# A change to a kernel

A Trainium2 kernel in raw Bass. Each change is traced through the code before it is run; then its result is given, and at the end why.

## The inputs

The reference program's inputs, by name, type and shape:

~~~text
x: float32 [100000, 128]
src: int32 [50000]
dst: int32 [50000]
edge_weight: float32 [50000]
L0_gnn_weight: float32 [128, 128]
L0_gnn_bias: float32 [128]
L1_gnn_W: float32 [8, 128, 128]
L1_gnn_b: float32 [8, 128]
L2_gnn_W_self: float32 [128, 128]
L2_gnn_b_self: float32 [128]
L2_gnn_W_nb: float32 [128, 128]
L2_gnn_b_nb: float32 [128]
L2_gnn_gamma: float32 [128]
L2_gnn_beta: float32 [128]
L3_gnn_W_self: float32 [128, 128]
L3_gnn_b_self: float32 [128]
L3_gnn_W_neigh: float32 [128, 128]
L3_gnn_b_neigh: float32 [128]
~~~

## The kernel

This version passes the check below. Parts that the changes do not touch are left out, as marked.

~~~python
from contextlib import ExitStack, contextmanager
import concourse.bass as bass
from concourse import mybir
F32 = mybir.dt.float32
I32 = mybir.dt.int32
BF16 = mybir.dt.bfloat16
F16 = mybir.dt.float16
ALU = mybir.AluOpType
ACT = mybir.ActivationFunctionType
AX = mybir.AxisListType
P = 128
D = 128
GROUP = 256
BLOCK = 512
PER = BLOCK // P
RING = 8
SLOTS = 4
BIG = 1.0e30
HALF_SCALE = 2048.0
# ... lines 20 to 25 stand in the diff
        self.NB = -(-(n_nodes + GROUP) // (BLOCK * SLOTS)) * SLOTS
        self.NP = self.NB * BLOCK
        self.NG = self.NP // GROUP
        self.NC = -(-n_edges // (P * RING)) * RING
        self.EP = self.NC * P
        self.KEY_PAD = self.NP - GROUP
        self.RB = self.NC // 4
        self.SP = 125
        self.SW = n_edges // self.SP
# ... lines 35 to 40 stand in the diff
    def __init__(self, nc, ctx, d):
        def sb(name, shape, dt):
            return ctx.enter_context(nc.sbuf_tensor(name, shape, dt))
        self.bank = [ctx.enter_context(nc.psum_tensor(f"bank{i}", [P, 512], F32)) for i in range(8)]
        self.iota_free = sb("iota_free", [P, 512], F32)
        self.iota_half = sb("iota_half", [P, 1024], F16)
        self.iota_part = sb("iota_part", [P, 1], F32)
        self.group_base = sb("group_base", [P, d.NG], F32)
        self.ident = sb("ident", [P, P], F32)
        self.before = sb("before", [P, P], F16)
# ... lines 51 to 56 left out
        self.key_dst = sb("key_dst", [P, d.NC], F32)
        self.ev = sb("ev", [P, d.NC], F32)
        self.row_src = sb("row_src", [P, d.NC], I32)
        self.row_dst = sb("row_dst", [P, d.NC], I32)
        self.w_in = sb("w_in", [P, d.NC], F32)
        self.w_alpha = sb("w_alpha", [P, d.NC], F32)
        self.w_mean = sb("w_mean", [P, d.NC], F32)
        self.w_gcn = sb("w_gcn", [P, d.NC], F32)
        self.records = sb("records", [P, d.NC, 4], F32)
        self.s_key = sb("s_key", [P, d.NC], F32)
        self.s_row = sb("s_row", [P, d.NC], I32)
        self.s_ev = sb("s_ev", [P, d.NC], F32)
# ... lines 69 to 74 stand in the diff
        self.w2n = sb("w2n", [P, D], F32)
        self.w3s = sb("w3s", [P, D], F32)
        self.w3n = sb("w3n", [P, D], F32)
# ... lines 78 to 84 left out
def semaphores(nc):
    taken = []
    def take(name):
        taken.append(nc.alloc_semaphore(name))
        return taken[-1]
    yield take
    nc.clear_and_free_semaphores(taken)
    nc.all_engine_barrier()
def chain(engine, semaphore):
    count = [0]
    def link(instruction):
        count[0] += 1
        instruction.then_inc(semaphore, 1)
        engine.wait_ge(semaphore, count[0])
    return link
# ... lines 100 to 109 left out
def phase_constants(nc, d, m):
    with ExitStack() as ctx:
        take = ctx.enter_context(semaphores(nc))
# ... lines 113 to 116 left out
        block = ctx.enter_context(nc.Block())
        @block.gpsimd
        def _(pool):
            nc.gpsimd.iota(iota_i[:], pattern=[[1, 1024]], base=0, channel_multiplier=0).then_inc(iotas, 1)
            nc.gpsimd.iota(part_i[:], pattern=[[0, 1]], base=0, channel_multiplier=1).then_inc(iotas, 1)
        @block.vector
        def _(dve):
            link = chain(dve, done)
            dve.wait_ge(iotas, 2)
            nc.vector.tensor_copy(m.iota_half[:], iota_i[:])
            nc.vector.tensor_copy(m.iota_part[:], part_i[:])
# ... lines 128 to 133 stand in the diff
            nc.vector.tensor_scalar(m.group_base[:], m.iota_free[:, 0:d.NG], float(GROUP), None, ALU.mult)
            nc.vector.tensor_scalar(m.ident[:], m.iota_free[:, 0:P], m.iota_part[:], None, ALU.is_equal)
            nc.vector.tensor_scalar(m.before[:], m.iota_free[:, 0:P], m.iota_part[:], None, ALU.is_gt)
def phase_weights(nc, d, m, a):
    with ExitStack() as ctx:
        take = ctx.enter_context(semaphores(nc))
        def sb(name, shape, dt):
            return ctx.enter_context(nc.sbuf_tensor(name, shape, dt))
# ... lines 142 to 151 left out
        step = take("weights_step")
        block = ctx.enter_context(nc.Block())
# ... lines 154 to 158 left out
        def _(sp):
            for tile, source in singles:
                sp.dma_start(tile[:], source).then_inc(loaded, 16)
            sp.dma_start(rel[:], a["L1_gnn_W"].rearrange("r i o -> i r o")).then_inc(loaded, 16)
            for k in range(3):
                sp.dma_start(rel_b[k:k + 1, :, :], a["L1_gnn_b"].unsqueeze(0)).then_inc(loaded, 16)
                for i, name in enumerate(biases):
                    sp.dma_start(bias[k:k + 1, i, :], a[name].unsqueeze(0)).then_inc(loaded, 16)
            sp.dma_start(m.gamma[:, 0, :], a["L2_gnn_gamma"].partition_broadcast(P)).then_inc(loaded, 16)
            sp.dma_start(m.beta[:, 0, :], a["L2_gnn_beta"].partition_broadcast(P)).then_inc(loaded, 16)
        @block.vector
        def _(dve):
# ... lines 171 to 197 left out
def phase_edges(nc, d, m, a):
    with ExitStack() as ctx:
        take = ctx.enter_context(semaphores(nc))
# ... lines 201 to 203 left out
        rows_f = [ctx.enter_context(nc.sbuf_tensor(f"rowsf_{n}", [P, 4, P], F32)) for n in names[:2]]
# ... lines 205 to 207 left out
        as_float = take("rows_as_float")
        turned = take("rows_turned")
        copied = take("rows_copied")
        masked = take("rows_masked")
        block = ctx.enter_context(nc.Block())
        pieces = rows_pieces(d)
        @block.sync
        def _(sp):
            sp.wait_ge(filled, 1)
            for n, tile in zip(names, rows):
                for k, p0, np_, e0, w in pieces:
                    sp.dma_start(tile[p0:p0 + np_, k, 0:w],
                                 a[n][e0:e0 + (np_ - 1) * P + w].rearrange("(p w) -> p w", w=w)).then_inc(loaded, 16)
        @block.vector
        def _(dve):
# ... lines 223 to 240 left out
        def _(pe):
            pe.wait_ge(as_float, 1)
            for i, tile in enumerate((rows_f[0], rows_f[1], rows[2])):
                for k in range(4):
                    last = nc.tensor.transpose(m.bank[i][:, k * d.RB:(k + 1) * d.RB], tile[0:d.RB, k, :],
                                               m.ident[0:d.RB, 0:d.RB])
            last.then_inc(turned, 1)
def phase_segments(nc, d, m, a, weights_dram):
    SP, SW = d.SP, d.SW
    with ExitStack() as ctx:
        take = ctx.enter_context(semaphores(nc))
        def sb(name, shape, dt=F32):
            return ctx.enter_context(nc.sbuf_tensor(name, shape, dt))
        def sem(name):
            return take(name)
        dst_i, prev_i, next_i = (sb(n, [SP, SW], I32) for n in ("sg_dst", "sg_prev", "sg_next"))
        ev = sb("sg_ev", [SP, SW])
        same_prev, same_next, ends = sb("same_prev", [SP, SW]), sb("same_next", [SP, SW]), sb("seg_ends", [SP, SW])
# ... lines 259 to 267 left out
        filled, loaded, step = sem("sg_filled"), sem("sg_loaded"), sem("sg_step")
        col_ready, row_done, row_ready, col_done = sem("sg_col_ready"), sem("sg_row_done"), sem("sg_row_ready"), sem("sg_col_done")
        shifted, expd, rooted, stored = sem("sg_shifted"), sem("sg_exp"), sem("sg_rooted"), sem("sg_stored")
        w_ready, reloaded, turned = sem("sg_w_ready"), sem("sg_reloaded"), sem("sg_turned")
        deg_ready = sem("sg_deg_ready")
        block = ctx.enter_context(nc.Block())
# ... lines 274 to 295 left out
        def _(dve):
# ... lines 297 to 313 left out
            def scan(k, out, data0, data1, op0, op1, row0, start, backwards):
# ... lines 315 to 319 left out
                first = 0 if backwards else 1
# ... lines 321 to 350 left out
        def _(act):
            act.wait_ge(shifted, 1)
            nc.scalar.activation(alpha[:], ex[:], ACT.Exp).then_inc(expd, 1)
            act.wait_ge(deg_ready, 1)
            nc.scalar.activation(rsq[:], work2[:], ACT.Sqrt).then_inc(rooted, 1)
        @block.tensor
        def _(pe):
# ... lines 358 to 372 left out
            last.then_inc(turned, 1)
def phase_histogram(nc, d, m, norm_dram, sorts):
    with ExitStack() as ctx:
        take = ctx.enter_context(semaphores(nc))
        def sb(name, shape, dt):
            return ctx.enter_context(nc.sbuf_tensor(name, shape, dt))
        def sem(name):
            return take(name)
# ... lines 381 to 387 left out
        incl = sb("incl", [P, 2, d.NG], F32)
        incl_i = sb("incl_i", [P, 2, d.NG], I32)
# ... lines 390 to 395 stand in the diff
        block = ctx.enter_context(nc.Block())
        def hist_ap(k):
            return hist[k // 4][0:d.TH, (k % 4) * P:(k % 4 + 1) * P]
        @block.vector
        def _(dve):
            link = chain(dve, step)
            with dve.Fori(0, d.NC // U) as i:
                for u in range(U):
# ... lines 404 to 409 left out
                    nc.vector.tensor_scalar(oh_dst[:, s, :], m.iota_half[:, 0:d.NG], sorts.dst_group[:, col], None, ALU.is_equal).then_inc(built, 1)
# ... lines 411 to 414 left out
            link(nc.vector.memset(zeros[:], 0.0))
            for k in range(2):
# ... lines 417 to 422 stand in the diff
            nc.vector.tensor_scalar(incl_i[:], incl_i[:], 7, None, ALU.arith_shift_right)
            nc.vector.tensor_scalar(start_i[:, 0, :], start_i[:, 0, :], 7, None, ALU.arith_shift_right)
# ... lines 425 to 432 left out
        def _(act):
            act.wait_ge(at_least_one, 1)
            nc.scalar.activation(deg_r[:], deg[:], ACT.Sqrt).then_inc(rooted, 1)
        @block.tensor
        def _(pe):
            pe.sem_inc(used, 2)
# ... lines 439 to 456 left out
        def _(sp):
            sp.wait_ge(table_ready, 1)
            sp.dma_start(norm_dram.rearrange("(k r l) o -> r k (l o)", k=d.KH, l=P), deg_r[:]).then_inc(stored, 16)
            sp.wait_ge(stored, 16)
class Sorts:
    def __init__(self, nc, ctx, d):
        def sb(name, shape, dt=F32):
            return ctx.enter_context(nc.sbuf_tensor(name, shape, dt))
# ... lines 465 to 470 left out
        self.cut = sb("cut_i", [P, 5, d.NC], I32)
def phase_digits(nc, d, m, s):
    with ExitStack() as ctx:
        take = ctx.enter_context(semaphores(nc))
        step = take("digits_step")
        block = ctx.enter_context(nc.Block())
        @block.vector
        def _(dve):
            link = chain(dve, step)
            for k, key in enumerate((m.key_src, m.key_src, m.key_src, m.key_dst)):
                last = nc.vector.tensor_copy(s.cut[:, k, :], key[:])
            link(last)
            nc.vector.tensor_scalar(s.cut[:, 0, :], s.cut[:, 0, :], 7, None, ALU.arith_shift_right)
            nc.vector.tensor_scalar(s.cut[:, 1, :], s.cut[:, 1, :], 127, None, ALU.bitwise_and)
            nc.vector.tensor_scalar(s.cut[:, 2, :], s.cut[:, 2, :], 8, None, ALU.arith_shift_right)
            link(nc.vector.tensor_scalar(s.cut[:, 3, :], s.cut[:, 3, :], 8, None, ALU.arith_shift_right))
            for k, out in enumerate((s.src_tile, s.src_node, s.src_group, s.dst_group)):
                nc.vector.tensor_copy(out[:], s.cut[:, k, :])
            nc.vector.tensor_copy(m.records[:, :, 0], m.row_dst[:])
            nc.vector.tensor_copy(m.records[:, :, 1], m.key_src[:])
            nc.vector.tensor_copy(m.records[:, :, 2], m.ev[:])
            nc.vector.tensor_copy(m.records[:, :, 3], m.ev[:])
def phase_rank(nc, d, m, s, norm_dram):
    with ExitStack() as ctx:
        take = ctx.enter_context(semaphores(nc))
        def sb(name, shape, dt):
            return ctx.enter_context(nc.sbuf_tensor(name, shape, dt))
        def sem(name):
            return take(name)
        one_hot = sb("rank_hot", [P, 4, d.NG], F16)
        unused = sb("rank_unused", [P, 4, d.NG], BF16)
        index = sb("norm_index", [P, RING], I32)
# ... lines 503 to 505 left out
        index_staged = sem("norm_index_staged")
        past_wait = sem("norm_past_wait")
        gathered = [sem(f"norm_gathered{u}") for u in range(RING)]
        counted, copied, step = sem("rank_counted"), sem("norm_copied"), sem("rank_step")
        block = ctx.enter_context(nc.Block())
        @block.vector
        def _(dve):
# ... lines 513 to 559 left out
        def _(pe):
            def chunk(c, slot):
                pe.wait_ge(hot_built, c + 1)
                wait_from(pe, counted, c)
                wait_from(pe, read, c - 3)
                nc.tensor.matmul(m.bank[slot][:, 0:d.NG], m.before[:], one_hot[:, slot, :], start=True, stop=False)
                nc.tensor.matmul(m.bank[slot][:, 0:d.NG], m.ones_half[:], s.earlier[:, slot, :], start=False,
                                 stop=True).then_inc(ranked, 1)
            for c in range(4):
                chunk(c, c)
            with pe.Fori(1, d.NC // 4) as i:
                for u in range(4):
                    chunk(i * 4 + u, u)
        @block.gpsimd
        def _(pool):
            with pool.Fori(0, d.NC // RING) as i:
                nc.gpsimd.tensor_copy(index[:], m.row_src[:, bass.ds(i * RING, RING)]).then_inc(index_staged, 1)
                pool.wait_ge(index_staged, i + 1)
                pool.sem_inc(past_wait, 1)
                for u in range(RING):
                    nc.gpsimd.indirect_dma_start(
                        out=norms[:, u:u + 1], out_offset=None, in_=norm_dram,
                        in_offset=bass.IndirectOffsetOnAxis(ap=index[:, u:u + 1], axis=0)).then_inc(gathered[u], 16)
                for u in range(RING):
                    pool.wait_ge(gathered[u], (i + 1) * 16)
                nc.gpsimd.tensor_copy(norm_out[:, bass.ds(i * RING, RING)], norms[:]).then_inc(copied, 1)
                pool.wait_ge(copied, i + 1)
                pool.sem_inc(past_wait, 1)
def phase_scatter(nc, d, m, s, sorted_dram):
    with ExitStack() as ctx:
        take = ctx.enter_context(semaphores(nc))
        def sb(name, shape, dt):
            return ctx.enter_context(nc.sbuf_tensor(name, shape, dt))
        def sem(name):
            return take(name)
        index = sb("place_index", [P, 2, RING], I32)
# ... lines 596 to 598 left out
        staged, past_wait = sem("record_staged"), sem("record_past_wait")
        scattered = [[sem(f"scattered{h}_{u}") for u in range(RING)] for h in range(2)]
        all_done, loaded, step = sem("scatter_done"), sem("sorted_loaded"), sem("sorted_step")
        block = ctx.enter_context(nc.Block())
        rounds = d.NC // RING
        @block.gpsimd
        def _(pool):
# ... lines 606 to 629 left out
            pool.sem_inc(all_done, 1)
        @block.sync
        def _(sp):
            sp.wait_ge(all_done, 1)
            sp.dma_start(back[:], sorted_dram.rearrange("(p c) f -> p c f", c=d.NC)).then_inc(loaded, 16)
        @block.vector
        def _(dve):
            link = chain(dve, step)
            dve.wait_ge(loaded, 16)
            nc.vector.tensor_copy(m.s_row[:], back[:, :, 0])
            nc.vector.tensor_copy(m.s_key[:], back[:, :, 1])
            link(nc.vector.tensor_copy(m.s_ev[:], back[:, :, 2]))
            link(nc.vector.tensor_copy(m.s_ev_parts[:, :, 0], m.s_ev[:]))
# ... lines 643 to 648 stand in the diff
        self.k = k + (u - lag) // SLOTS
        self.u = (u - lag) % SLOTS
        self.b = self.k * SLOTS + self.u
        self.pair = self.u % 2
def over_blocks(engine, d, lags, body):
    def known(step):
        def at(lag):
            here = At(step // SLOTS, step % SLOTS, lag)
            return here if 0 <= here.b < d.NB else None
        body(at)
    for step in range(2 * SLOTS):
        known(step)
    with engine.Fori(2, d.NB // SLOTS - 1) as k:
        for u in range(SLOTS):
            body(lambda lag: At(k, u, lag))
    for step in range(d.NB - SLOTS, d.NB + lags):
        known(step)
# ... lines 666 to 672 stand in the diff
    unscale = 1.0 / HALF_SCALE if n_sums == 2 else 1.0
    n_parts = 4 if kind == REL else n_sums
# ... lines 675 to 677 left out
    scale_lag = root_lag + 1
    norm_lag = scale_lag + 1
    out_lag = norm_lag + 1
    with ExitStack() as ctx:
        take = ctx.enter_context(semaphores(nc))
        def sb(name, shape, dt=F32):
            return ctx.enter_context(nc.sbuf_tensor(f"{kind}_{name}", shape, dt))
        def sem(name):
            return take(f"{kind}_{name}")
        index = sb("index", [P, RING], I32)
        raw = sb("raw", [P, RING, D])
# ... lines 689 to 694 stand in the diff
        y = sb("y", [P, SLOTS, PER, D])
        out = sb("out", [P, SLOTS, PER, D])
# ... lines 697 to 718 left out
            shift_u = sb("shift_u", [P, SLOTS, PER])
            stats_u = sb("stats_u", [P, SLOTS, PER, 6])
# ... lines 721 to 726 stand in the diff
        hot_built, pairs_done = sem("hot_built"), sem("pairs_done")
        x_loaded = [sem(f"x_loaded{u}") for u in range(SLOTS)]
        stored = [sem(f"stored{u}") for u in range(SLOTS)]
        agg_summed, agg_copied = sem("agg_summed"), sem("agg_copied")
        x_turned, xt_copied = sem("x_turned"), sem("xt_copied")
        y_ready, summed = sem("y_ready"), sem("summed")
        x_used = sem("x_used") if att else summed
        stats_done, moments_done, rooted, inverted, scaled, normed = (sem(n) for n in (
            "stats_done", "moments_done", "rooted", "inverted", "scaled", "normed"))
        zeroed, step = sem("zeroed"), sem("step")
        if att:
            own_copied, agg_rooted, mean_ready, u_rooted = sem("own_copied"), sem("agg_rooted"), sem("mean_ready"), sem("u_rooted")
            k_step, var_ready, var_rooted, k_ready, t_ready, t_scaled = (sem(n) for n in (
                "k_step", "var_ready", "var_rooted", "k_ready", "t_ready", "t_scaled"))
        agg_ps = m.bank[0:2]
# ... lines 742 to 744 left out
        ev_ps = m.bank[6:8]
        norm_ps = m.bank[7]
        block = ctx.enter_context(nc.Block())
        def slot(c):
            return bass.ds(c % RING, 1)
        def part(c, k):
            return parts[:, bass.ds(c % RING * n_parts + k, 1), :].rearrange("p s f -> p (s f)")
        def flat(ap):
# ... lines 753 to 783 stand in the diff
                here = at(0)
                if here:
                    wait_from(sp, x_used, here.b - SLOTS + 1)
# ... lines 787 to 795 left out
                if here:
                    sp.wait_ge(normed, here.b + 1)
                    if isinstance(here.b, int) and (here.b + 1) * BLOCK > rows_out:
                        p = (rows_out - here.b * BLOCK) // PER
                        sp.dma_start(x_out[here.b * BLOCK:rows_out, :].rearrange("(p j) f -> p (j f)", j=PER),
                                     flat(out[0:p, here.u, :, :])).then_inc(stored[here.u], 16)
                    else:
                        sp.dma_start(x_out[bass.ds(here.b * BLOCK, BLOCK), :].rearrange("(p j) f -> p (j f)", j=PER),
                                     flat(out[:, here.u, :, :])).then_inc(stored[here.u], 16)
            over_blocks(sp, d, out_lag, body)
            for u in range(SLOTS):
                sp.wait_ge(stored[u], 16 * (d.NB // SLOTS))
        @block.scalar
        def _(act):
# ... lines 810 to 812 left out
            def high(c, g):
                act.wait_ge(raw_ready, c + 1)
# ... lines 815 to 824 stand in the diff
                        with act.While(lambda: act.snap(chunk) < act.snap(end[here.u * 2 + h])):
                            act.reg_add(chunk, chunk, 1)
                            high(act.snap(chunk), here.b * 2 + h)
                here = at(1)
                if here:
# ... lines 830 to 834 left out
                    act.wait_ge(agg_summed, here.b + 1)
# ... lines 836 to 840 left out
                    nc.scalar.activation(agg[:, q, :], agg_ps[q][:], ACT.Copy, scale=unscale).then_inc(agg_copied, 1)
# ... lines 842 to 857 left out
                if here and att:
                    act.wait_ge(mean_ready, here.b + 1)
                    nc.scalar.activation(u_norm[:, here.u, :], mean_sq[:, here.u, :], ACT.Sqrt, scale=float(D)).then_inc(u_rooted, 1)
# ... lines 861 to 865 left out
                if here:
                    act.wait_ge(scaled, here.b + 1)
                    wait_from(act, stored[here.u], here.k * 16)
                    for j in range(PER):
# ... lines 870 to 876 stand in the diff
            end = [dve.alloc_register(f"{kind}_dve_end{i}") for i in range(2 * SLOTS)]
            dve.reg_mov(chunk, 0)
            if kind == REL:
                nc.vector.memset(parts[:, 3:RING * n_parts:n_parts, :], 0.0).then_inc(zeroed, 1)
                dve.wait_ge(zeroed, 1)
            def low(c, between=lambda half: None):
                rows = raw[:, slot(c), :].rearrange("p s f -> p (s f)")
                dve.wait_ge(hi_done, c + 1)
                if n_sums == 2:
                    nc.vector.scalar_tensor_tensor(part(c, 1), rows, weight[:, bass.ds(c, 1)], part(c, 0), ALU.mult,
                                                   ALU.subtract).then_inc(raw_free, 1)
# ... lines 888 to 891 left out
                nc.vector.scalar_tensor_tensor(left, rows, weight[:, bass.ds(c, 1)], part(c, 0), ALU.mult,
                                               ALU.subtract).then_inc(raw_free, 1)
# ... lines 894 to 896 left out
                dve.wait_ge(raw_free, c + 1 + RING)
# ... lines 898 to 900 left out
                nc.vector.tensor_tensor(part(c, 2), left, part(c, 1), ALU.subtract).then_inc(low_done, 1)
            def one_hot(c, g, half):
                to = slice(half * (GROUP // 2), (half + 1) * (GROUP // 2))
# ... lines 904 to 914 stand in the diff
                    dve.wait_ge(x_loaded[here.u], (here.k + 1) * 16)
                    if kind == ATT:
                        dve.wait_ge(agg_rooted, here.b + 1)
                        dve.wait_ge(own_copied, here.b + 1)
                        nc.vector.tensor_scalar(inv[:, here.u, :], agg_norm[:, here.u, :], NORM_EPS, None, ALU.add).then_inc(step, 1)
                        nc.vector.tensor_tensor(flat(xb[:, here.u, :, :]), flat(x[:, here.u, :, :]), flat(m.beta[:]), ALU.add).then_inc(x_used, 1)
                        dve.wait_ge(step, here.b * 5 + 1)
                        nc.vector.reciprocal(inv[:, here.u, :], inv[:, here.u, :]).then_inc(step, 1)
                        dve.wait_ge(step, here.b * 5 + 2)
# ... lines 924 to 930 left out
                        last.then_inc(step, 1)
                        dve.wait_ge(step, here.b * 5 + 3)
                        dve.sem_inc(past_dve_wait, 1)
# ... lines 934 to 939 left out
                        dve.wait_ge(step, here.b * 5 + 5)
# ... lines 941 to 946 left out
                    elif not att:
                        nc.vector.scalar_tensor_tensor(flat(y[:, here.u, :, :]), y_ps[here.pair][:], 0.0,
                                                       flat(x[:, here.u, :, :]), ALU.max, ALU.add).then_inc(summed, 1)
                here = at(4)
                if here and att:
# ... lines 952 to 956 left out
                    dve.wait_ge(k_step, here.b * 5 + 2)
                    nc.vector.tensor_tensor(s_sq[:, here.u, :], s_[:, here.u, :], s_[:, here.u, :], ALU.mult).then_inc(k_step, 1)
# ... lines 959 to 965 stand in the diff
                        g = first.b * 2 + h
                        one_hots(dve.snap(chunk), g)
                        with dve.While(lambda: dve.snap(chunk) < dve.snap(end[first.u * 2 + h])):
# ... lines 969 to 975 left out
                if here and att:
# ... lines 977 to 979 left out
                    nc.vector.tensor_tensor(k_[:, here.u, :], k_[:, here.u, :], s_[:, here.u, :], ALU.mult).then_inc(k_step, 1)
                    dve.wait_ge(k_step, here.b * 5 + 5)
                    nc.vector.scalar_tensor_tensor(shift_u[:, here.u, :], mean, -1.0, k_[:, here.u, :], ALU.mult, ALU.mult).then_inc(k_ready, 1)
# ... lines 983 to 999 left out
                if last_one:
                    dve.wait_ge(inverted, last_one.b + 1)
                    nc.vector.scalar_tensor_tensor(shift[:, last_one.u, :], moments[:, last_one.u, :, 0], -1.0,
                                                   scale[:, last_one.u, :], ALU.mult, ALU.mult).then_inc(scaled, 1)
                if here:
                    dve.wait_ge(stats_done, here.b + 1)
                    dve.sem_inc(past_dve_wait, 1)
# ... lines 1007 to 1013 stand in the diff
            end = [pe.alloc_register(f"{kind}_pe_end{i}") for i in range(2 * SLOTS)]
            pe.reg_mov(chunk, 0)
            pe.sem_inc(pairs_done, RING)
            def pair(c, g, h, here, stop):
                window = slice(h * GROUP, (h + 1) * GROUP)
                one_hot = hot[:, slot(c + g), :].rearrange("p s n -> p (s n)")
# ... lines 1020 to 1022 left out
                else:
                    pe.wait_ge(raw_free, c + 1 + RING)
                if kind == REL:
                    nc.tensor.matmul(ev_ps[here.pair][:, window], part(c, 3), one_hot, start=False, stop=stop)
                for k in range(n_sums):
# ... lines 1028 to 1036 stand in the diff
                    for h in range(2):
                        g = here.b * 2 + h
                        for sums in (agg_ps, ev_ps)[:1 + (kind == REL)]:
                            nc.tensor.matmul(sums[here.pair][:, h * GROUP:(h + 1) * GROUP], m.zeros[:, 0:P], m.zeros[:, 0:GROUP],
                                             start=True, stop=False)
                        with pe.While(lambda: pe.snap(chunk) < pe.snap(end[here.u * 2 + h])):
                            pair(pe.snap(chunk), g, h, here, False)
                            pe.reg_add(chunk, chunk, 1)
# ... lines 1045 to 1050 stand in the diff
                        for j in range(PER):
                            last = nc.tensor.transpose(xt_ps[:, j * P:(j + 1) * P], x[:, here.u, j, :], m.ident[:])
                        last.then_inc(x_turned, 1)
                here = at(1)
                if here:
                    q = here.pair
                    sums = y_ps[q]
                    pe.wait_ge(agg_copied, here.b + 1)
# ... lines 1059 to 1065 left out
                    for j in range(PER):
                        window = slice(j * D, (j + 1) * D)
# ... lines 1068 to 1075 left out
                        else:
                            nc.tensor.matmul(own_ps[q][:, window], xT[j], m.w2s[:], start=False, stop=j == PER - 1)
                            last = nc.tensor.matmul(sums[:, window], aggT[j], m.w2n[:], start=True, stop=True)
                    if att:
                        wait_from(pe, agg_rooted, here.b)
# ... lines 1081 to 1087 stand in the diff
def program(nc, *args):
    a = dict(zip(NAMES, args))
    result = args[len(NAMES)]
    d = Dims(a["x"].shape[0], a["src"].shape[0])
# ... lines 1092 to 1097 stand in the diff
        m = Memory(nc, ctx, d)
        with ExitStack() as prep:
            s = Sorts(nc, prep, d)
            phase_constants(nc, d, m)
            phase_weights(nc, d, m, a)
            phase_edges(nc, d, m, a)
            phase_segments(nc, d, m, a, weights_dram)
            phase_digits(nc, d, m, s)
# ... lines 1106 to 1116 stand in the diff
    from concourse.bass_utils import run_bass_kernel_spmd
    nc = bacc.Bacc("TRN2", target_bir_lowering=False, num_devices=1)
    arrays, args = {}, []
    for name in NAMES:
        value = np.ascontiguousarray(inputs[name])
        arrays[f"in_{name}"] = value
        args.append(nc.dram_tensor(f"in_{name}", value.shape, mybir.dt.from_np(value.dtype), kind="ExternalInput").ap())
    args.append(nc.dram_tensor("out_0", arrays["in_x"].shape, F32, kind="ExternalOutput").ap())
    program(nc, *args)
    results = run_bass_kernel_spmd(nc, [arrays], core_ids=[0])
    return results.results[0]["out_0"]
~~~

## The check

Each version is built for the chip and then run in the instruction-level simulator with its race detector on. The run must end, and the outputs must be finite and agree with the reference within bounds. A version can fail by a data race, a semaphore race, a deadlock, NaN or inf, wrong values, a read of memory that it has not written, or a refusal by the build. The simulator fills memory that was never written with NaN and refuses most reads of bytes that still belong to an earlier tile.

## Change 1, to the kernel above

~~~diff
--- before.py
+++ after.py
@@ -20,6 +20,7 @@
 LN_EPS = 1e-5
 NORM_EPS = 1e-9
 N_REL = 8
+SPAN = 3
 class Dims:
     def __init__(self, n_nodes, n_edges):
         self.N, self.E = n_nodes, n_edges
@@ -35,6 +36,10 @@
         self.TILES = self.NP // P
         self.KH = -(-self.TILES // P)
         self.TH = self.TILES // self.KH
+        self.NQ = self.NB * SPAN
+        self.WT = -(-self.NB // P)
+        self.WP = self.NB // self.WT
+        assert self.WP * self.WT == self.NB
         assert self.KEY_PAD >= n_nodes and self.SP * self.SW == n_edges and self.TH * self.KH == self.TILES
         assert self.NC <= 512 and self.NG <= 512 and self.RB <= P and n_nodes % PER == 0
 class Memory:
@@ -69,6 +74,12 @@
         self.s_ev_parts = sb("s_ev_parts", [P, d.NC, 3], BF16)
         self.end_dst = sb("end_dst", [1, d.NG], I32)
         self.end_src = sb("end_src", [1, d.NG], I32)
+        self.start = sb("start", [1, 2, d.NG], F32)
+        self.regular = sb("regular", [1, 1], I32)
+        self.b_key, self.b_row = sb("b_key", [P, d.NQ], F32), sb("b_row", [P, d.NQ], I32)
+        self.b_gcn, self.b_alpha, self.b_mean = (sb(n, [P, d.NQ], F32) for n in ("b_gcn", "b_alpha", "b_mean"))
+        self.bs_key, self.bs_row, self.bs_ev = sb("bs_key", [P, d.NQ], F32), sb("bs_row", [P, d.NQ], I32), sb("bs_ev", [P, d.NQ], F32)
+        self.first_col = sb("first_col", [P, 3], F32)
         self.w0 = sb("w0", [P, D], F32)
         self.w1 = sb("w1", [P, D], F32)
         self.w2s = sb("w2s", [P, D], F32)
@@ -128,6 +139,8 @@
             nc.vector.memset(m.ones[:], 1.0)
             nc.vector.memset(m.ones_col[:], 1.0)
             nc.vector.memset(m.ones_half[:], 1.0)
+            nc.vector.memset(m.first_col[:, 0:1], 1.0)
+            nc.vector.memset(m.first_col[:, 1:3], 0.0)
             nc.vector.memset(m.zeros[:], 0.0)
             nc.vector.memset(m.eps_col[:], LN_EPS)
             link(nc.vector.tensor_copy(m.iota_free[:], iota_i[:, 0:512]))
@@ -390,6 +403,8 @@
         start_f = sb("start_f", [P, d.NG], F32)
         start_i = sb("start_i", [P, 2, d.NG], I32)
         zeros = sb("h_zeros", [P, d.NG], F32)
+        in_block = sb("in_block", [1, 2, d.NB], F32)
+        most = sb("most", [1, 1], F32)
         built, used, step = sem("hist_built"), sem("hist_used"), sem("hist_step")
         at_least_one, rooted, table_ready, stored = sem("hist_max"), sem("hist_root"), sem("hist_table"), sem("hist_stored")
         hist = m.bank[0:-(-d.KH // 4)]
@@ -417,6 +432,12 @@
                 last = nc.vector.tensor_tensor_scan(incl[:, k, :], m.bank[2 + k][:, 0:d.NG], zeros[:], 0.0, ALU.add, ALU.add)
             link(last)
             nc.vector.tensor_copy(incl_i[:], incl[:])
+            for k in range(2):
+                last = nc.vector.tensor_tensor(m.start[0:1, k, :], incl[0:1, k, :], m.bank[2 + k][0:1, 0:d.NG], ALU.subtract)
+            link(last)
+            link(nc.vector.tensor_tensor(in_block[:], incl[0:1, :, 1:d.NG:2], m.start[0:1, :, 0:d.NG:2], ALU.subtract))
+            link(nc.vector.tensor_reduce(most[:], in_block[:], AX.XY, ALU.max))
+            nc.vector.tensor_scalar(m.regular[:], most[:], float(SPAN * P), None, ALU.is_le)
             link(nc.vector.tensor_tensor(start_f[:], incl[:, 0, :], m.bank[2][:, 0:d.NG], ALU.subtract))
             link(nc.vector.tensor_copy(start_i[:, 0, :], start_f[:]))
             link(nc.vector.tensor_copy(start_i[:, 1, :], start_f[:]))
@@ -643,6 +664,97 @@
             link(nc.vector.tensor_tensor(rest[:], m.s_ev[:], m.s_ev_parts[:, :, 0], ALU.subtract))
             link(nc.vector.tensor_copy(m.s_ev_parts[:, :, 1], rest[:]))
             link(nc.vector.tensor_tensor(m.s_ev_parts[:, :, 2], rest[:], m.s_ev_parts[:, :, 1], ALU.subtract))
+def phase_blocks(nc, d, m, starts_dram, flat_dst, flat_src):
+    with ExitStack() as ctx:
+        take = ctx.enter_context(semaphores(nc))
+        def sb(name, shape, dt=F32):
+            return ctx.enter_context(nc.sbuf_tensor(name, shape, dt))
+        def sem(name):
+            return take(name)
+        rows_f = sb("rows_float", [P, 2, d.NC])
+        orders = [(1, flat_dst, [m.key_dst[:], rows_f[:, 0, :], m.w_gcn[:], m.w_alpha[:], m.w_mean[:]],
+                   [m.b_key, m.b_row, m.b_gcn, m.b_alpha, m.b_mean]),
+                  (0, flat_src, [m.s_key[:], rows_f[:, 1, :], m.s_ev[:]], [m.bs_key, m.bs_row, m.bs_ev])]
+        width = SPAN * P
+        recs = [sb(f"recs{o}", [d.RB, 4, P, len(f)]) for o, _, f, _ in orders]
+        wins = [sb(f"wins{o}", [d.WP, d.WT, width, len(f)]) for o, _, f, _ in orders]
+        tails = [sb(f"tails{o}", [1, width, len(f)]) for o, _, f, _ in orders]
+        first_f = sb("first_f", [d.WP, 2, d.WT])
+        at_f = sb("at_f", [d.WP, 2, d.WT])
+        at_i = sb("at_i", [d.WP, 2, d.WT], I32)
+        as_float, turned, copied, step = sem("bl_as_float"), sem("bl_turned"), sem("bl_copied"), sem("bl_step")
+        starts_out, starts_in, tails_ready, flat_out = sem("bl_starts_out"), sem("bl_starts_in"), sem("bl_tails"), sem("bl_flat_out")
+        at_ready, cut, cut_turned, placed = sem("bl_at_ready"), sem("bl_cut"), sem("bl_cut_turned"), sem("bl_placed")
+        block = ctx.enter_context(nc.Block())
+        fields = [(o, i, k) for i, (o, _, f, _) in enumerate(orders) for k in range(len(f))]
+        cuts = [(o, i, k, j) for o, i, k in fields for j in range(SPAN)]
+        @block.sync
+        def _(sp):
+            sp.dma_start(starts_dram, m.start[0:1, :, :]).then_inc(starts_out, 16)
+            sp.wait_ge(starts_out, 16)
+            for o in range(2):
+                for t in range(d.WT):
+                    sp.dma_start(first_f[:, o, t:t + 1],
+                                 starts_dram[0, o, t * d.WP * 2:(t + 1) * d.WP * 2].rearrange("(p two) -> p two", two=2)[:, 0:1]).then_inc(starts_in, 16)
+            sp.wait_ge(tails_ready, 1)
+            for i, (o, flat, f, _) in enumerate(orders):
+                n = len(f)
+                sp.dma_start(flat[d.EP * n:(d.EP + width) * n].unsqueeze(0), tails[i][:].rearrange("o e f -> o (e f)")).then_inc(flat_out, 16)
+            for i, (o, flat, f, _) in enumerate(orders):
+                sp.wait_ge(copied, len(fields) if i else len(orders[0][2]))
+                n = len(f)
+                sp.dma_start(flat[0:d.EP * n].rearrange("(k r w) -> r k w", k=4, r=d.RB),
+                             recs[i][:].rearrange("r k e f -> r k (e f)")).then_inc(flat_out, 16)
+        @block.vector
+        def _(dve):
+            link = chain(dve, step)
+            nc.vector.tensor_copy(rows_f[:, 0, :], m.row_src[:])
+            nc.vector.tensor_copy(rows_f[:, 1, :], m.s_row[:]).then_inc(as_float, 1)
+            for i, (o, _, f, _) in enumerate(orders):
+                link(nc.vector.memset(tails[i][:], 0.0))
+                link(nc.vector.memset(tails[i][:, :, 0], -1.0))
+            nc.vector.engine_nop().then_inc(tails_ready, 1)
+            dve.wait_ge(starts_in, 32 * d.WT)
+            for i, (o, _, f, _) in enumerate(orders):
+                last = nc.vector.tensor_scalar(at_f[:, o, :], first_f[:, o, :], float(len(f)), None, ALU.mult)
+            link(last)
+            nc.vector.tensor_copy(at_i[:], at_f[:]).then_inc(at_ready, 1)
+            for x, (o, i, k) in enumerate(fields):
+                dve.wait_ge(turned, x + 1)
+                nc.vector.tensor_copy(recs[i][:, :, :, k], m.bank[x % 4][0:d.RB, :].rearrange("r (k e) -> r k e", k=4)).then_inc(copied, 1)
+            for x, (o, i, k, j) in enumerate(cuts):
+                out = orders[i][3][k][:, j:d.NQ:SPAN]
+                dve.wait_ge(cut_turned, x + 1)
+                if k == 0:
+                    last = nc.vector.tensor_tensor(out, m.bank[4 + x % 4][:, 0:d.NB], m.group_base[:, 0:d.NG:2], ALU.subtract)
+                else:
+                    last = nc.vector.tensor_copy(out, m.bank[4 + x % 4][:, 0:d.NB])
+                last.then_inc(placed, 1)
+        @block.tensor
+        def _(pe):
+            pe.wait_ge(as_float, 1)
+            for x, (o, i, k) in enumerate(fields):
+                wait_from(pe, copied, x - 3)
+                for q in range(4):
+                    last = nc.tensor.transpose(m.bank[x % 4][0:d.RB, q * P:(q + 1) * P],
+                                               orders[i][2][k][:, q * d.RB:(q + 1) * d.RB], m.ident[:])
+                last.then_inc(turned, 1)
+            for x, (o, i, k, j) in enumerate(cuts):
+                pe.wait_ge(cut, 16 * d.WT * (i + 1))
+                wait_from(pe, placed, x - 3)
+                for t in range(d.WT):
+                    last = nc.tensor.transpose(m.bank[4 + x % 4][:, t * d.WP:(t + 1) * d.WP],
+                                               wins[i][:, t, j * P:(j + 1) * P, k], m.ident[0:d.WP, 0:d.WP])
+                last.then_inc(cut_turned, 1)
+        @block.gpsimd
+        def _(pool):
+            pool.wait_ge(at_ready, 1)
+            pool.wait_ge(flat_out, 64)
+            for i, (o, flat, f, _) in enumerate(orders):
+                for t in range(d.WT):
+                    nc.gpsimd.indirect_dma_start(
+                        out=wins[i][:, t, :, :].rearrange("p e f -> p (e f)"), out_offset=None, in_=flat.unsqueeze(1),
+                        in_offset=bass.IndirectOffsetOnAxis(ap=at_i[:, o, t:t + 1], axis=0)).then_inc(cut, 16)
 GCN, REL, ATT, SAGE = "gcn", "rel", "att", "sage"
 class At:
     def __init__(self, k, u, lag=0):
@@ -666,7 +778,7 @@
 def wait_from(engine, semaphore, value):
     if not isinstance(value, int) or value > 0:
         engine.wait_ge(semaphore, value)
-def phase_layer(nc, d, m, kind, x_in, x_out, rows_out, row, key, weight, ends):
+def phase_layer(nc, d, m, kind, x_in, x_out, rows_out, row, key, weight, ends, b_row, b_key, b_weight):
     att, transposed = kind == ATT, kind in (ATT, SAGE)
     n_sums = 2 if kind in (ATT, SAGE) else 3
     part_type = F16 if n_sums == 2 else BF16
@@ -689,6 +801,9 @@
         parts = sb("parts", [P, RING * n_parts, D], part_type)
         resid = sb("resid", [P, RING, D]) if n_sums == 3 else None
         hot = sb("hot", [P, RING, GROUP], part_type)
+        b_index = sb("b_index", [P, SLOTS * SPAN], I32)
+        b_raw = sb("b_raw", [P, SLOTS * SPAN, D])
+        b_hot = sb("b_hot", [P, 2 * SPAN, BLOCK])
         x = sb("x", [P, SLOTS, PER, D])
         agg = sb("agg", [P, 2, BLOCK])
         xt = sb("xt", [P, 2, BLOCK])
@@ -721,6 +836,8 @@
         past_wait, past_dve_wait = sem("past_wait"), sem("past_dve_wait")
         index_staged = sem("index_staged")
         gathered = [sem(f"gathered{u}") for u in range(RING)]
+        b_gathered = [sem(f"b_gathered{u}") for u in range(SLOTS * SPAN)]
+        b_index_staged, b_hot_built = sem("b_index_staged"), sem("b_hot_built")
         raw_ready, raw_free = sem("raw_ready"), sem("raw_free")
         hi_done, mid_done = sem("hi_done"), sem("mid_done")
         low_done = sem("low_done") if n_sums == 3 else None
@@ -753,31 +870,52 @@
             return ap.rearrange("p j f -> p (j f)")
         @block.gpsimd
         def _(pool):
-            pool.sem_inc(raw_free, RING)
-            half = RING // 2
-            def gather(i, h):
-                nc.gpsimd.tensor_copy(index[:, h * half:(h + 1) * half],
-                                      row[:, bass.ds(i * RING + h * half, half)]).then_inc(index_staged, 1)
-                pool.wait_ge(index_staged, i * 2 + h + 1)
-                for u in range(h * half, (h + 1) * half):
-                    pool.wait_ge(raw_free, i * RING + u + 1)
-                    pool.sem_inc(past_wait, 1)
+            half_b = SLOTS // 2
+            def gather_blocks(k, h):
+                wait_from(pool, agg_summed, (k - 1) * SLOTS + (h + 1) * half_b)
+                window = slice(h * half_b * SPAN, (h + 1) * half_b * SPAN)
+                nc.gpsimd.tensor_copy(b_index[:, window], b_row[:, bass.ds((k * SLOTS + h * half_b) * SPAN, half_b * SPAN)]).then_inc(
+                    b_index_staged, 1)
+                pool.wait_ge(b_index_staged, k * 2 + h + 1)
+                pool.sem_inc(past_wait, 1)
+                for u in range(window.start, window.stop):
                     nc.gpsimd.indirect_dma_start(
-                        out=raw[:, u, :], out_offset=None, in_=x_in,
-                        in_offset=bass.IndirectOffsetOnAxis(ap=index[:, u:u + 1], axis=0)).then_inc(gathered[u], 16)
-            def pass_on(i, h):
-                for u in range(h * half, (h + 1) * half):
-                    pool.wait_ge(gathered[u], (i + 1) * 16)
-                    pool.sem_inc(raw_ready, 1)
-            gather(0, 0)
-            gather(0, 1)
-            pass_on(0, 0)
-            with pool.Fori(1, d.NC // RING) as i:
-                gather(i, 0)
-                pass_on(i - 1, 1)
-                gather(i, 1)
-                pass_on(i, 0)
-            pass_on(d.NC // RING - 1, 1)
+                        out=b_raw[:, u, :], out_offset=None, in_=x_in,
+                        in_offset=bass.IndirectOffsetOnAxis(ap=b_index[:, u:u + 1], axis=0)).then_inc(b_gathered[u], 16)
+            regular = pool.alloc_register(f"{kind}_pool_regular")
+            pool.reg_load(regular, m.regular[0:1, 0:1])
+            with pool.If(pool.snap(regular) > 0):
+                gather_blocks(0, 0)
+                gather_blocks(0, 1)
+                with pool.Fori(1, d.NB // SLOTS) as k:
+                    gather_blocks(k, 0)
+                    gather_blocks(k, 1)
+            with pool.Else():
+                pool.sem_inc(raw_free, RING)
+                half = RING // 2
+                def gather(i, h):
+                    nc.gpsimd.tensor_copy(index[:, h * half:(h + 1) * half],
+                                          row[:, bass.ds(i * RING + h * half, half)]).then_inc(index_staged, 1)
+                    pool.wait_ge(index_staged, i * 2 + h + 1)
+                    for u in range(h * half, (h + 1) * half):
+                        pool.wait_ge(raw_free, i * RING + u + 1)
+                        pool.sem_inc(past_wait, 1)
+                        nc.gpsimd.indirect_dma_start(
+                            out=raw[:, u, :], out_offset=None, in_=x_in,
+                            in_offset=bass.IndirectOffsetOnAxis(ap=index[:, u:u + 1], axis=0)).then_inc(gathered[u], 16)
+                def pass_on(i, h):
+                    for u in range(h * half, (h + 1) * half):
+                        pool.wait_ge(gathered[u], (i + 1) * 16)
+                        pool.sem_inc(raw_ready, 1)
+                gather(0, 0)
+                gather(0, 1)
+                pass_on(0, 0)
+                with pool.Fori(1, d.NC // RING) as i:
+                    gather(i, 0)
+                    pass_on(i - 1, 1)
+                    gather(i, 1)
+                    pass_on(i, 0)
+                pass_on(d.NC // RING - 1, 1)
         @block.sync
         def _(sp):
             def body(at):
@@ -815,10 +953,9 @@
                 act.wait_ge(pairs_done, c + g + 1)
                 nc.scalar.activation(part(c, 0), raw[:, slot(c), :].rearrange("p s f -> p (s f)"), ACT.Copy,
                                      scale=weight[:, bass.ds(c, 1)]).then_inc(hi_done, 1)
-            high(0, 0)
-            def body(at):
+            def body(at, by_block):
                 here = at(0)
-                if here:
+                if here and not by_block:
                     if here.u == 0:
                         act.reg_load(end, ends[0:1, bass.ds(here.b * 2, 2 * SLOTS)])
                     for h in range(2):
@@ -870,7 +1007,13 @@
                         last = nc.scalar.activation(out[:, here.u, j, :], y[:, here.u, j, :], ACT.Identity,
                                                     bias=shift[:, here.u, j:j + 1], scale=scale[:, here.u, j:j + 1])
                     last.then_inc(normed, 1)
-            over_blocks(act, d, norm_lag, body)
+            regular = act.alloc_register(f"{kind}_act_regular")
+            act.reg_load(regular, m.regular[0:1, 0:1])
+            with act.If(act.snap(regular) > 0):
+                over_blocks(act, d, norm_lag, lambda at: body(at, True))
+            with act.Else():
+                high(0, 0)
+                over_blocks(act, d, norm_lag, lambda at: body(at, False))
         @block.vector
         def _(dve):
             chunk = dve.alloc_register(f"{kind}_dve_chunk")
@@ -904,11 +1047,10 @@
                 dve.wait_ge(pairs_done, c + g + 1)
                 return nc.vector.tensor_scalar(hot[:, slot(c + g), to].rearrange("p s n -> p (s n)"), m.iota_half[:, to],
                                                m.group_base[:, bass.ds(g, 1)], key[:, bass.ds(c, 1)], ALU.add, ALU.is_equal)
-            low(0)
             def one_hots(c, g):
                 one_hot(c, g, 0)
                 one_hot(c, g, 1).then_inc(hot_built, 1)
-            def body(at):
+            def body(at, by_block):
                 here = at(node_lag)
                 if here:
                     dve.wait_ge(y_ready, here.b + 1)
@@ -959,7 +1101,13 @@
                     dve.wait_ge(k_step, here.b * 5 + 3)
                     nc.vector.tensor_tensor(s_var[:, here.u, :], s_sq[:, here.u, :], var, ALU.mult).then_inc(var_ready, 1)
                 first = at(0)
-                if first:
+                if first and by_block:
+                    wait_from(dve, agg_summed, first.b - 1)
+                    for j in range(SPAN):
+                        q = bass.ds(first.b * SPAN + j, 1)
+                        nc.vector.tensor_scalar(b_hot[:, first.pair * SPAN + j, :], m.iota_half[:, 0:BLOCK], b_key[:, q], b_weight[:, q],
+                                                ALU.is_equal, ALU.mult).then_inc(b_hot_built, 1)
+                elif first:
                     if first.u == 0:
                         dve.reg_load(end, ends[0:1, bass.ds(first.b * 2, 2 * SLOTS)])
                     for h in range(2):
@@ -1007,7 +1155,13 @@
                     for j in range(PER):
                         last = nc.vector.bn_aggr(moments[:, here.u, j, :], stats[:, here.u, j, :])
                     last.then_inc(moments_done, 1)
-            over_blocks(dve, d, scale_lag, body)
+            regular = dve.alloc_register(f"{kind}_dve_regular")
+            dve.reg_load(regular, m.regular[0:1, 0:1])
+            with dve.If(dve.snap(regular) > 0):
+                over_blocks(dve, d, scale_lag, lambda at: body(at, True))
+            with dve.Else():
+                low(0)
+                over_blocks(dve, d, scale_lag, lambda at: body(at, False))
         @block.tensor
         def _(pe):
             chunk = pe.alloc_register(f"{kind}_pe_chunk")
@@ -1028,9 +1182,20 @@
                     last = nc.tensor.matmul(agg_ps[here.pair][:, window], part(c, k), one_hot, start=False,
                                             stop=stop and k == n_sums - 1)
                 last.then_inc(pairs_done, 1)
-            def body(at):
+            def body(at, by_block):
                 here = at(0)
-                if here:
+                if here and by_block:
+                    wait_from(pe, agg_copied, here.b - 1)
+                    for j in range(SPAN):
+                        u = here.u * SPAN + j
+                        one_hot = b_hot[:, here.pair * SPAN + j, :]
+                        pe.wait_ge(b_hot_built, here.b * SPAN + j + 1)
+                        pe.wait_ge(b_gathered[u], (here.k + 1) * 16)
+                        if kind == REL:
+                            nc.tensor.matmul(ev_ps[here.pair][0:3, :], m.first_col[:], one_hot, start=j == 0, stop=j == SPAN - 1)
+                        last = nc.tensor.matmul(agg_ps[here.pair][:], b_raw[:, u, :], one_hot, start=j == 0, stop=j == SPAN - 1)
+                    last.then_inc(agg_summed, 1)
+                elif here:
                     if here.u == 0:
                         pe.reg_load(end, ends[0:1, bass.ds(here.b * 2, 2 * SLOTS)])
                     wait_from(pe, agg_copied, here.b - 1)
@@ -1045,6 +1210,7 @@
                         pair(pe.snap(chunk), g, h, here, True)
                     pe.wait_ge(pairs_done, pe.snap(chunk) + (here.b * 2 + 2 + RING))
                     pe.sem_inc(agg_summed, 1)
+                if here:
                     if transposed:
                         pe.wait_ge(x_loaded[here.u], (here.k + 1) * 16)
                         wait_from(pe, xt_copied, here.b)
@@ -1081,7 +1247,12 @@
                         for j in range(PER):
                             last = nc.tensor.matmul(norm_ps[:, j:j + 1], square[:, q, j:BLOCK:PER], m.ones_col[:], start=True, stop=True)
                     last.then_inc(y_ready, 1)
-            over_blocks(pe, d, 1, body)
+            regular = pe.alloc_register(f"{kind}_pe_regular")
+            pe.reg_load(regular, m.regular[0:1, 0:1])
+            with pe.If(pe.snap(regular) > 0):
+                over_blocks(pe, d, 1, lambda at: body(at, True))
+            with pe.Else():
+                over_blocks(pe, d, 1, lambda at: body(at, False))
 NAMES = ["x", "src", "dst", "edge_weight", "L0_gnn_weight", "L0_gnn_bias", "L1_gnn_W", "L1_gnn_b", "L2_gnn_W_self",
          "L2_gnn_b_self", "L2_gnn_W_nb", "L2_gnn_b_nb", "L2_gnn_gamma", "L2_gnn_beta", "L3_gnn_W_self",
          "L3_gnn_b_self", "L3_gnn_W_neigh", "L3_gnn_b_neigh"]
@@ -1092,6 +1263,9 @@
     weights_dram = nc.dram_tensor("weights_scratch", [3, d.E], F32).ap()
     norm_dram = nc.dram_tensor("norm_scratch", [d.NP, 1], F32).ap()
     sorted_dram = nc.dram_tensor("sorted_scratch", [d.EP, 4], F32).ap()
+    starts_dram = nc.dram_tensor("starts_scratch", [1, 2, d.NG], F32).ap()
+    flat_dst = nc.dram_tensor("flat_dst_scratch", [(d.EP + SPAN * P) * 5], F32).ap()
+    flat_src = nc.dram_tensor("flat_src_scratch", [(d.EP + SPAN * P) * 3], F32).ap()
     x1 = nc.dram_tensor("x1_scratch", [d.NP, D], F32).ap()
     x2 = nc.dram_tensor("x2_scratch", [d.NP, D], F32).ap()
     with ExitStack() as ctx:
@@ -1106,11 +1280,12 @@
             phase_histogram(nc, d, m, norm_dram, s)
             phase_rank(nc, d, m, s, norm_dram)
             phase_scatter(nc, d, m, s, sorted_dram)
+        phase_blocks(nc, d, m, starts_dram, flat_dst, flat_src)
         by_dst = (m.row_src, m.key_dst)
-        phase_layer(nc, d, m, GCN, a["x"], x1, d.NP, *by_dst, m.w_gcn, m.end_dst)
-        phase_layer(nc, d, m, REL, x1, x2, d.NP, m.s_row, m.s_key, m.s_ev, m.end_src)
-        phase_layer(nc, d, m, ATT, x2, x1, d.NP, *by_dst, m.w_alpha, m.end_dst)
-        phase_layer(nc, d, m, SAGE, x1, result, d.N, *by_dst, m.w_mean, m.end_dst)
+        phase_layer(nc, d, m, GCN, a["x"], x1, d.NP, *by_dst, m.w_gcn, m.end_dst, m.b_row, m.b_key, m.b_gcn)
+        phase_layer(nc, d, m, REL, x1, x2, d.NP, m.s_row, m.s_key, m.s_ev, m.end_src, m.bs_row, m.bs_key, m.bs_ev)
+        phase_layer(nc, d, m, ATT, x2, x1, d.NP, *by_dst, m.w_alpha, m.end_dst, m.b_row, m.b_key, m.b_alpha)
+        phase_layer(nc, d, m, SAGE, x1, result, d.N, *by_dst, m.w_mean, m.end_dst, m.b_row, m.b_key, m.b_mean)
 def kernel(**inputs):
     import numpy as np
     import concourse.bacc as bacc
~~~

### Trace

1. Hunks in order.
 - `SPAN = 3`; `NQ`, `WT`, `WP` added to the dimensions, with an assert.
 - `Memory`: `start`, `regular`, eight `b_*`/`bs_*` tiles [P, NQ], `first_col`.
 - Constants: two memsets of `first_col`.
 - Histogram: `in_block`, `most`, and DVE operations writing `m.start` and `m.regular`.
 - New `phase_blocks`: `recs`, `wins`, `tails`, `first_f`, `at_f`, `at_i`; all eight banks; twelve semaphores, including `flat_out`, `cut`, `cut_turned`, `placed`; DRAM `starts_dram`, `flat_dst`, `flat_src`.
 - `phase_layer`: `b_index`, `b_raw`, `b_hot`, `b_gathered[12]`, `b_index_staged`, `b_hot_built`; Pool, ACT, DVE and PE branch on `m.regular`.
 - `program`: three scratch tensors, the new phase call and new arguments.

2. Histogram. Is `m.start` read too early? `incl` is complete at `link(last)`, the two subtractions end in `link(last)`, and `in_block` and `most` are linked. For block b, `in_block` is `incl[2b+1] - start[2b]`, the edges of its two groups, and `1:d.NG:2` has NB entries. `m.regular` has no link, but its readers sit in later phases, after the all-engine barrier in `semaphores`. Each subtraction has only one PSUM operand. Closed.

3. Flat layout. `recs[r, k, e, f]` receives the transpose of columns `q*RB .. (q+1)*RB`, so column c = k*RB + r lies at flat element c*P*n. `(k r w)` agrees. A window starting at s reads up to (s+384)*n elements, and s ≤ EP, so the allocation `(d.EP + SPAN * P) * n` holds it. The overhang is written by `tails`: zeros, then key -1. After subtraction of the block base, -1 matches no value in 0..511. Keys of later blocks become 512 or more, so they match nothing either. Rows in the tail are 0, a legal index. No NaN arises here.

4. Banks in `phase_blocks`. Fields x = 0..7 use banks 0..3; at x = 4 PE waits `copied >= 1`, at x = 7 `copied >= 4`. Cuts x = 0..23 use banks 4..7; at x = 4 PE waits `placed >= 1`, at x = 23 `placed >= 20`. Each wait covers the last reader of that bank. Width NB is at most 256, because NG ≤ 512. Closed.

5. Handshakes on `starts_in` and `flat_out`. DVE waits `starts_in >= 32 * d.WT`: 2*WT DMAs of 16, the full total. Pool waits `flat_out >= 64`: four DMAs of 16, again the full total. SP waits `copied` at 5, then 8; those increments come from DVE alone, in its FIFO. No cycle appears: SP issues the start loads before `tails_ready`, and DVE raises `tails_ready` before waiting on `starts_in`. Both closed.

6. Handshake on `cut`. Pool issues, after one pair of waits, `for i ... for t ... nc.gpsimd.indirect_dma_start(...).then_inc(cut, 16)`. There is no wait between i = 0 and i = 1. PE does `pe.wait_ge(cut, 16 * d.WT * (i + 1))`. With WT = 1, the first cut waits for 16 and the last cut for 32; 32 increments are in flight. With WT = 2 the values are 32 and 64, with 64 in flight.
 Question: does 16 mean that `wins[0]` has landed? The Trainium skill, on why a DMA increments its semaphore by 16, says that up to 16 engines each post their +1 independently, and that with two DMAs in flight on one semaphore a lower threshold can be filled by the later DMA's early engines. It asks for one semaphore per in-flight slot. Nothing orders gather 1's increments after gather 0's: both come from Pool, and DMAs on one queue are not ordered in completion.
 For example, 12 increments of gather 0 and 4 of gather 1 satisfy `cut >= 16`; PE then transposes `wins[0][:, 0, 0:128, 0]` while some partitions are unwritten. The waits at x = 0..14 (15 cuts of order 0) have this flaw; x = 15..23 wait for the total and are sound. This suspicion stays open as a fault: a wait that different increments can meet.

7. Index for those gathers. `at_i` is written under `at_ready`, which Pool waits for. Elsewhere `pool.sem_inc(past_wait, 1)` stands between a wait and an indirect DMA; here it does not. What that marker is needed for is not printed, so nothing is concluded.

8. Layer gathers. At k = 0 both calls have no wait (-2 and 0). At k = 1, h = 0 waits `agg_summed >= 2`, so blocks 0 and 1 have consumed slots 0..5; h = 1 waits 4, covering slots 6..11. At the last k the same spacing holds. PE waits `b_gathered[u] >= (k+1)*16`, a semaphore per slot, and a slot's next gather follows `agg_summed`, which follows that wait. This is sound, in contrast with step 6. `b_index` is rewritten only after the same point.

9. `b_hot` and PSUM. DVE for block b waits `agg_summed >= b - 1`, so block b-2, which used the same pair, is finished. PE waits `b_hot_built >= 3b + j + 1`; at b = 5, j = 2 that is 18, matching three increments per block. The bank is reused after `agg_copied >= b - 1`. `start=j == 0` opens one group per bank, with 512 columns filling it. For REL, `first_col` puts the weight sum in row 0 and zeros in rows 1 and 2. Which rows of `ev_ps` are read is in left-out lines.

10. Branches. All four engines read one `m.regular`, so they take the same side. `raw_free`, `high(0, 0)` and `low(0)` move into the Else side together, so the old path keeps its initial credits. On the block side no wait uses `raw_ready`, `hi_done` or `hot_built` in the printed lines. PE now runs the x transposes under `if here:` for both forms. No missing producer is seen.

11. Space. Growth is about 28 KiB in `Memory` at NB = 256 and 18 KiB per layer; the total cannot be formed from the printed lines, and nothing there points to the 208 KiB limit.

12. Weighing. The only printed fault is `cut`: an intermediate threshold over concurrent SWDGE gathers. A race detector should report it in `phase_blocks`, ahead of any layer, whichever branch the data later select. Doubt remains on whether the simulator treats the increments of one Pool queue as ordered; if so, the rest appears sound. Forecast: a semaphore race at PE's first wait on `cut`.

Verdict before the run: it fails with a semaphore race (chance of passing: 35 in 100).

### Result

The version was refused by the build.

~~~text
ValueError: Your last dimension for starts_scratch ap.ap=[[2, 98]] isn't contiguous! This results in O(n) DMAs for 1 element each. Fix or silence with `dma_start(..., allow_slow_non_contiguous=True)` or `with nc.allow_non_contiguous_dma(reason=...)`, which add [1, 1] padding
  line 1300, in kernel: program(nc, *args)
  line 1283, in program: phase_blocks(nc, d, m, starts_dram, flat_dst, flat_src)
  line 691, in phase_blocks: @block.sync
  line 697, in _: sp.dma_start(first_f[:, o, t:t + 1],
~~~

## Trying a fix

The message names `starts_scratch` with `[[2, 98]]`. The build stops at `sp.dma_start(first_f[:, o, t:t + 1],`. The change rearranges `2 * d.WP` starts as `(p two) -> p two` and takes `[:, 0:1]`: with the size-one dimension gone, 98 elements lie two apart, one descriptor each. `d.WP` is thus 98. The repair here reads contiguous runs: load both starts of a block into a wider `first_f` and let DVE pick the even one, leaving `starts_dram` and `at_f` as they are. The other printed new transfers have contiguous last dimensions. The refusal also stopped the check before step 6's fault on `cut`, which stands: order 0's wait can be met by order 1's gathers. One semaphore per order makes both waits full totals.

~~~diff
--- before.py
+++ after.py
@@ -680,10 +680,11 @@
         wins = [sb(f"wins{o}", [d.WP, d.WT, width, len(f)]) for o, _, f, _ in orders]
         tails = [sb(f"tails{o}", [1, width, len(f)]) for o, _, f, _ in orders]
-        first_f = sb("first_f", [d.WP, 2, d.WT])
+        first_f = sb("first_f", [d.WP, 2, d.WT, 2])
         at_f = sb("at_f", [d.WP, 2, d.WT])
         at_i = sb("at_i", [d.WP, 2, d.WT], I32)
         as_float, turned, copied, step = sem("bl_as_float"), sem("bl_turned"), sem("bl_copied"), sem("bl_step")
         starts_out, starts_in, tails_ready, flat_out = sem("bl_starts_out"), sem("bl_starts_in"), sem("bl_tails"), sem("bl_flat_out")
-        at_ready, cut, cut_turned, placed = sem("bl_at_ready"), sem("bl_cut"), sem("bl_cut_turned"), sem("bl_placed")
+        at_ready, cut_turned, placed = sem("bl_at_ready"), sem("bl_cut_turned"), sem("bl_placed")
+        cut = [sem(f"bl_cut{i}") for i in range(2)]
         block = ctx.enter_context(nc.Block())
         fields = [(o, i, k) for i, (o, _, f, _) in enumerate(orders) for k in range(len(f))]
@@ -695,6 +696,6 @@
             for o in range(2):
                 for t in range(d.WT):
-                    sp.dma_start(first_f[:, o, t:t + 1],
-                                 starts_dram[0, o, t * d.WP * 2:(t + 1) * d.WP * 2].rearrange("(p two) -> p two", two=2)[:, 0:1]).then_inc(starts_in, 16)
+                    sp.dma_start(first_f[:, o, t, :],
+                                 starts_dram[0, o, t * d.WP * 2:(t + 1) * d.WP * 2].rearrange("(p two) -> p two", two=2)).then_inc(starts_in, 16)
             sp.wait_ge(tails_ready, 1)
             for i, (o, flat, f, _) in enumerate(orders):
@@ -717,5 +718,5 @@
             dve.wait_ge(starts_in, 32 * d.WT)
             for i, (o, _, f, _) in enumerate(orders):
-                last = nc.vector.tensor_scalar(at_f[:, o, :], first_f[:, o, :], float(len(f)), None, ALU.mult)
+                last = nc.vector.tensor_scalar(at_f[:, o, :], first_f[:, o, :, 0], float(len(f)), None, ALU.mult)
             link(last)
             nc.vector.tensor_copy(at_i[:], at_f[:]).then_inc(at_ready, 1)
@@ -741,5 +742,5 @@
                 last.then_inc(turned, 1)
             for x, (o, i, k, j) in enumerate(cuts):
-                pe.wait_ge(cut, 16 * d.WT * (i + 1))
+                pe.wait_ge(cut[i], 16 * d.WT)
                 wait_from(pe, placed, x - 3)
                 for t in range(d.WT):
@@ -755,5 +756,5 @@
                     nc.gpsimd.indirect_dma_start(
                         out=wins[i][:, t, :, :].rearrange("p e f -> p (e f)"), out_offset=None, in_=flat.unsqueeze(1),
-                        in_offset=bass.IndirectOffsetOnAxis(ap=at_i[:, o, t:t + 1], axis=0)).then_inc(cut, 16)
+                        in_offset=bass.IndirectOffsetOnAxis(ap=at_i[:, o, t:t + 1], axis=0)).then_inc(cut[i], 16)
 GCN, REL, ATT, SAGE = "gcn", "rel", "att", "sage"
 class At:
~~~

Each partition now receives two adjacent starts, so the refused stride is gone; `starts_in` still totals `32 * d.WT`. `first_f` grows by `8 * d.WT` bytes per partition, and one semaphore is added. Order 0's wait counts only its own gathers. Risks remain in code that no run has reached: the missing `past_wait` marker before these gathers, the wide gather from `flat.unsqueeze(1)`, the space total and the four branches. They keep the chance moderate. Chance of passing: 55 in 100.

The patched version passed the check.

The run confirms that the refusal is gone and that the patched version passes; it was not run on a chip. The load now reads adjacent pairs, which meets the build's rule without an override, at the price of odd starts that nothing uses. Each of the 98 partitions still needs its own short run, now of two elements instead of one, so the patch quiets the check and does not reduce the number of pieces that the load is cut into. The `cut` hunk keeps both orders' gathers in flight, but no run tested it alone, so it is not shown that the check would have reported step 6's race. The forecast's remaining risks did not stop the run.

## Why change 1 failed

The build's message decides the case: in a kernel in raw Bass, like this one, it refuses a DMA whose last dimension is not contiguous unless that is explicitly allowed. The Trainium skill's page on DMA gives the ground: a strided last dimension lowers to one descriptor per element, and the data should be rearranged. Before the change nothing was exposed, because `starts_dram` and its load did not exist.

On a chip. The build refuses this version, so no program exists and nothing reaches a chip.

The trace in hindsight. Step 5 is where the fault was missed. It counted the `starts_in` loads ("2*WT DMAs of 16") and closed without writing out their source pattern; step 1 listed `starts_dram` only by name. Step 12's "The only printed fault is `cut`" was therefore false: this load stands in the same printed diff, and the build met it first.

Step 6 names a second fault, which was never run alone because the build stopped first and the patch then mended both. Its argument stands on the skill's rule about two DMAs in flight on one semaphore: order 1's increments are ordered neither after the first wait nor after the increments that this wait counts. In the patched version `cut[i]` gives each order its own semaphore, and `16 * d.WT` is that order's total. The numbers for the real case are the WT = 2 ones: 98 is not a multiple of `SLOTS`, and NB is at most 256, so NB = 196.

Step 11 left out the new buffers of `phase_blocks`: at WT = 2, `recs`, `wins` and `tails` take 16, 24 and 12 KiB per partition.

To carry over. For each new DMA, write both operands as [step, count] lists, ignoring dimensions of size one, and check that the last remaining dimension of the DRAM side has step 1, and that elements taken along an SBUF partition are adjacent too, above all after a `rearrange` followed by a one-wide slice. Where a stride in the last dimension is meant, the build of a kernel in raw Bass, like this one, takes it only if it is explicitly allowed.
